# A change to a kernel

A Trainium2 kernel in raw Bass. Each change is traced through the code before it is run; then its result is given, and at the end why.

## The inputs

The reference program's inputs, by name, type and shape:

~~~text
L0_attn_x: float32 [1, 2048, 256]
L0_attn_w_aq: float32 [4, 4, 256, 128]
L0_attn_w_ak: float32 [4, 256, 128]
L0_attn_w_av: float32 [4, 256, 128]
L0_attn_w_ao: float32 [4, 4, 128, 256]
L0_ffn_w_cls: float32 [64, 256]
L0_ffn_bias: float32 [64]
L0_ffn_w_gate_up: float32 [32, 256, 256]
L0_ffn_w_down: float32 [32, 128, 256]
~~~

## The kernel

This version passes the check below. Parts that the changes do not touch are left out, as marked.

~~~python
from contextlib import ExitStack
import numpy as np
import concourse.bass as bass
from concourse import mybir
F32 = mybir.dt.float32
F32R = mybir.dt.float32r
F16 = mybir.dt.float16
BF16 = mybir.dt.bfloat16
I16 = mybir.dt.int16
U32 = mybir.dt.uint32
ALU = mybir.AluOpType
ACT = mybir.ActivationFunctionType
AX = mybir.AxisListType.X
P = 128
T, M = 2048, 256
NT = T // P
MC = M // P
E, Z, K, CAP = 32, 32, 8, 128
EZ = E + Z
FF = 128
G, H, D = 4, 4, 128
SLOT_SUB = 8
SLOT_HI = CAP // SLOT_SUB
# ... lines 24 to 32 stand in the diff
NOT_CHOSEN = 1000.0
class Steps:
    def __init__(self, eng, sem):
        self.eng, self.sem, self.n = eng, sem, 0
    def __call__(self, ins):
        ins.then_inc(self.sem, 1)
# ... lines 39 to 44 stand in the diff
    c = {}
    c["ident"] = ident = sb("ident", [P, P], F32)
    c["ident16"] = ident16 = sb("ident16", [P, P], BF16)
    c["before"] = before = sb("before", [P, P], BF16)
    c["ones16"] = ones16 = sb("ones16", [P, P], BF16)
# ... lines 50 to 58 left out
    c["zeros"] = zeros = sb("zeros", [P, ROW], F32)
    made = ctx.enter_context(nc.semaphore("const_made"))
    with nc.Block() as block:
        @block.sync
        def _(sp):
            for q in range(4):
                ts = slice(q * NT // 4, (q + 1) * NT // 4)
                sp.dma_start(x[:, ts, :], x_in.rearrange("(t p) m -> p t m", p=P)[:, ts, :]).then_inc(x_loaded[q], 16)
        @block.gpsimd
        def _(pool):
# ... lines 69 to 107 left out
def layernorm(dve, v, x, x_loaded, stats, mv, small, var_ready, root_done, xn, xn_ready):
    for t in range(NT):
        if x_loaded is not None and t % (NT // 4) == 0:
            dve.wait_ge(x_loaded[t // (NT // 4)], 16)
        v(dve.bn_stats(stats[:, t, :], x[:, t, :]))
    v.done()
    for t in range(NT):
        v(dve.bn_aggr(mv[:, t, :], stats[:, t, :]))
    v.done()
    var, root, inv, tmp = (small[:, i, :] for i in range(4))
    dve.tensor_scalar(var, mv[:, :, 1], EPS_LN, None, ALU.add).then_inc(var_ready, 1)
    dve.wait_ge(root_done, 1)
    v(dve.reciprocal(inv, root))
    v.done()
    v(dve.tensor_tensor(tmp, inv, inv, ALU.mult))
    v.done()
    v(dve.tensor_tensor(tmp, tmp, var, ALU.mult))
    v.done()
    v(dve.tensor_scalar(tmp, tmp, -0.5, 1.5, ALU.mult, ALU.add))
    v.done()
    v(dve.tensor_tensor(inv, inv, tmp, ALU.mult))
    v.done()
    for t in range(NT):
        ins = dve.tensor_scalar(xn[:, t, :], x[:, t, :], mv[:, t, 0:1], inv[:, t:t + 1],
# ... lines 132 to 143 stand in the diff
    token_acc = [acc_dram[a][0:T, :].rearrange("(t p) m -> p t m", p=P) for a in range(SUMS)]
    with top:
        xt_bank = [top.enter_context(nc.psum_tensor(f"{n}_xt{i}", [P, 512], F32)) for i in range(2)]
        lg = top.enter_context(nc.psum_tensor(f"{n}_lg", [P, NT, EZ], F32))
        slot_bank = [top.enter_context(nc.psum_tensor(f"{n}_slot{i}", [P, 512], F32)) for i in range(2)]
        gu_bank = [top.enter_context(nc.psum_tensor(f"{n}_gu{i}", [P, 512], F32)) for i in range(2)]
        y_bank = [lg[:, i * HALF:i * HALF + M // EZ, :].rearrange("p t e -> p (t e)") for i in range(2)]
        rank = slot_bank[0][:, :].rearrange("p (t e) -> p t e", t=NT)
        tok_index = sb("tok_index", [P, E], U32)
        wgu = sb("wgu", [P, E, MC, 2 * FF], F32)
        wd = sb("wd", [P, E, M], F32)
        rows = sb("rows", [P, ROWS_IN, ROW], F32)
# ... lines 156 to 158 left out
        ys = sb("ys", [P, ROWS_OUT, M], F32)
        lo16 = sb("lo16", [P, E, NT], I16)
        hi16 = sb("hi16", [P, E, NT], I16)
        hot_hi = sb("hot_hi", [P, 2, EG, SLOT_HI, NT], F16)
        hot_lo = sb("hot_lo", [P, EG, SLOT_SUB, NT], F16)
        vals = sb("vals", [P, 2, EG, SLOT_SUB, NT], F16)
        picked = sb("picked", [P, SLOT_SUB, EG], F32)
# ... lines 166 to 171 stand in the diff
        bias = sb("bias", [P, EZ], F32, early)
        stats = sb("stats", [P, NT, 6], F32, early)
        mv = sb("mv", [P, NT, 2], F32, early)
        small = sb("small", [P, 9, NT], F32, early)
        xn = sb("xn", [P, NT, M], F32, early)
        xn_t = sb("xn_t", [P, MC, T], F32, early)
        score = sb("score", [P, NT, EZ], F32, early)
        biased = sb("biased", [P, NT, EZ], F32, early)
# ... lines 180 to 197 stand in the diff
        acc_zeroed = sem("acc_zeroed")
        fetched = [sem(f"fetched{i}") for i in range(E // FETCH)]
        gathered = [sem(f"gathered{i}") for i in range(ROWS_IN)]
# ... lines 201 to 208 stand in the diff
            sp.dma_start(wcls_raw[:, :], w["cls"]).then_inc(w_loaded, 16)
            sp.dma_start(bias[:, :], w["bias"].rearrange("(a n) -> a n", a=1).to_broadcast([P, EZ])).then_inc(w_loaded, 16)
            sp.dma_start(row_dram[T:T + P, :], c["zeros"][:, :]).then_inc(spare_zeroed, 16)
            def fetch(i):
                es = slice(i * FETCH, (i + 1) * FETCH)
                sp.dma_start(wgu[:, es].rearrange("p e c f -> p (e c) f"),
                             w["gate_up"][es].rearrange("e (c p) f -> p (e c) f", p=P)).then_inc(fetched[i], 16)
                sp.dma_start(wd[:, es], w["down"][es].rearrange("e p m -> p e m")).then_inc(fetched[i], 16)
            fetch(0)
# ... lines 218 to 235 stand in the diff
        def _(pool):
            def gather(e):
                if e >= ROWS_IN:
                    pool.wait_ge(y_done, e - ROWS_IN + 1)
                if e % EG == 0:
                    pool.wait_ge(slots_ready, e // EG + 1)
                pool.indirect_dma_start(
# ... lines 243 to 257 stand in the diff
            for e in range(E):
                scatter(e)
                if e + ROWS_IN < E:
# ... lines 261 to 308 stand in the diff
                    act.wait_ge(act_ready, e - 1)
                nc.scalar.activation(gate[:, e % 2, :], gu_bank[e % 2][:, 0:CAP], ACT.Silu).then_inc(silu_done, 1)
# ... lines 311 to 317 stand in the diff
                if e < E:
                    silu(e)
                if e > 0:
                    weigh(e - 1)
        @block.tensor
        def _(pe):
            pe.wait_ge(w_loaded, 32)
            for ch in range(MC):
                ins = pe.transpose(lg[:, ch, :], wcls_raw[:, ch * P:(ch + 1) * P], c["ident"][0:EZ, 0:EZ])
            ins.then_inc(cls_banked, 1)
            def logits(q):
                pe.wait_ge(xt_copied, q + 1)
                for t in range(2 * q, 2 * q + 2):
                    for ch in range(MC):
                        ins = pe.matmul(lg[:, t, :], xn_t[:, ch, t * P:(t + 1) * P], wcls_t[:, ch, :],
                                        start=ch == 0, stop=ch == MC - 1)
# ... lines 334 to 341 stand in the diff
                    for ch in range(MC):
                        ins = pe.transpose(xt_bank[q % 2][:, (t * MC + ch) * P:(t * MC + ch + 1) * P],
                                           xn[:, 2 * q + t, ch * P:(ch + 1) * P], c["ident"][:, :])
                ins.then_inc(xt_banked, 1)
                if q == 1:
# ... lines 347 to 350 left out
            for h in range(2):
                ts = slice(h * HALF, (h + 1) * HALF)
                pe.wait_ge(mask_ready, h + 1)
                pe.matmul(rank[:, ts, :], c["before"][:, :], mask16[:, ts, 0:E], start=h == 0, stop=False,
                          skip_group_check=True)
                ins = pe.matmul(rank[:, ts, :], c["away16"][:, :], mask16[:, ts, 0:E], start=False, stop=False,
                                skip_group_check=True)
                for t in range(h * HALF, min((h + 1) * HALF, NT - 1)):
                    ins = pe.matmul(rank[:, t + 1:, :], c["ones16"][:, :],
                                    mask16[:, t:t + 1, 0:E].to_broadcast([P, NT - 1 - t, E]),
                                    start=False, stop=t == NT - 2, skip_group_check=True)
            ins.then_inc(rank_ready, 1)
            def pick(g):
                pe.wait_ge(group_ready, g + 1)
                if g == 1:
                    pe.wait_ge(pos_read, 1)
                if g >= 2:
                    pe.wait_ge(slots_ready, g - 1)
                for t in range(NT):
                    ins = pe.matmul(slot_bank[(g + 1) % 2][:, 0:EG * SLOT_SUB],
# ... lines 371 to 373 left out
                ins.then_inc(picked_ready, 1)
# ... lines 375 to 378 left out
            def turn(e):
                pe.wait_ge(gathered[e % ROWS_IN], 16 * (e // ROWS_IN + 1))
                if e >= 2:
                    pe.wait_ge(rt_copied, e - 1)
                for ch in range(MC):
                    ins = pe.transpose(xt_bank[e % 2][:, ch * P:(ch + 1) * P], rows[:, e % ROWS_IN, ch * P:(ch + 1) * P],
                                       c["ident"][:, :])
                ins.then_inc(rt_banked, 1)
            def gate_up(e):
                if e % FETCH == 0:
                    pe.wait_ge(fetched[e // FETCH], 32)
# ... lines 390 to 392 left out
                for half in range(2):
                    for ch in range(MC):
                        ins = pe.matmul(gu_bank[e % 2][:, half * CAP:(half + 1) * CAP],
                                        wgu[:, e, ch, half * FF:(half + 1) * FF], rows_t[:, e % 2, ch, :],
                                        start=ch == 0, stop=ch == MC - 1)
                ins.then_inc(gu_banked, 1)
# ... lines 399 to 408 left out
            for e in range(E + 1):
                if e < E:
                    gate_up(e)
                if e + 1 < E:
# ... lines 413 to 415 left out
                for g in range(2, NG):
                    if e == PICK_AT[g]:
                        pick(g)
                    if e == PLACE_AT[g]:
                        place(g)
# ... lines 421 to 454 stand in the diff
            def choose(h):
                hs = slice(h * HALF, (h + 1) * HALF)
                dve.wait_ge(logits_ready, h + 1)
                v(dve.tensor_reduce(big[:, hs], lg[:, hs, :], AX, ALU.max))
                v.done()
                dve.tensor_tensor(biased[:, hs, :], lg[:, hs, :], over(big[:, hs], EZ), ALU.subtract).then_inc(shifted, 1)
                dve.wait_ge(exp_done, h + 1)
                v(dve.tensor_reduce(den[:, hs], score[:, hs, :], AX, ALU.add))
# ... lines 463 to 470 stand in the diff
                for t in range(h * HALF, (h + 1) * HALF):
                    v(dve.max(top8[:, t, :], biased[:, t, :]))
                v.done()
                for t in range(h * HALF, (h + 1) * HALF):
# ... lines 475 to 504 stand in the diff
            v(dve.tensor_scalar(lo16[:, :, :], pos16[:, :, :], SLOT_SUB - 1, None, ALU.bitwise_and))
            v.done()
            v(dve.tensor_tensor(hi16[:, :, :], pos16[:, :, :], lo16[:, :, :], ALU.subtract))
            v.done()
            def mark_hi(g):
                es = slice(g * EG, (g + 1) * EG)
                if g >= 2:
                    dve.wait_ge(picked_ready, g - 1)
                v(dve.tensor_tensor(hot_hi[:, g % 2],
                                    hi16[:, es, :].unsqueeze(2).to_broadcast([P, EG, SLOT_HI, NT]),
                                    c["iota_hi"][:, :, :].unsqueeze(1).to_broadcast([P, EG, SLOT_HI, NT]), ALU.is_equal))
            def mark_lo(g):
                es = slice(g * EG, (g + 1) * EG)
# ... lines 518 to 521 left out
                dve.tensor_tensor(vals[:, g % 2], hot_lo[:, :, :, :],
                                  c["token"][:, :].unsqueeze(1).unsqueeze(1).to_broadcast([P, EG, SLOT_SUB, NT]),
                                  ALU.mult).then_inc(group_ready, 1)
                dve.wait_ge(group_ready, g + 1)
            def spread_out(g):
                dve.wait_ge(picked_ready, g + 1)
                v(dve.tensor_tensor(picked[:, :, :], slot_bank[(g + 1) % 2][:, 0:EG * SLOT_SUB].rearrange("p (e b) -> p b e", e=EG),
                                    c["own"][:, :].unsqueeze(1).to_broadcast([P, SLOT_SUB, EG]), ALU.mult))
                v.done()
                v(dve.tensor_reduce(summed[:, :], picked[:, :, :], AX, ALU.add))
                v.done()
                dve.tensor_tensor(spread[:, :, :], summed[:, :].unsqueeze(1).to_broadcast([P, SLOT_HI, SLOT_SUB]),
                                  c["same_hi"][:, :].unsqueeze(2).to_broadcast([P, SLOT_HI, SLOT_SUB]),
                                  ALU.mult).then_inc(spread_ready, 1)
            def index(g):
                dve.wait_ge(slots_banked, g + 1)
                got = slot_bank[(g + 1) % 2][:, 256:256 + EG]
                v(dve.tensor_scalar(filler[:, :], got, 0.0, c["spare"][:, :], ALU.is_equal, ALU.mult))
                v.done()
                dve.scalar_tensor_tensor(tok_index[:, g * EG:(g + 1) * EG], got, -1.0, filler[:, :],
# ... lines 542 to 550 stand in the diff
            def copy_rows(e):
                dve.wait_ge(rt_banked, e + 1)
                if e >= 2:
                    dve.wait_ge(gu_banked, e - 1)
                dve.tensor_copy(rows_t[:, e % 2], xt_bank[e % 2][:, 0:M].rearrange("p (c s) -> p c s", c=MC)).then_inc(rt_copied, 1)
            def gated(e):
                dve.wait_ge(silu_done, e + 1)
                if e >= 2:
                    dve.wait_ge(y_banked, e - 1)
                dve.tensor_tensor(act_t[:, e % 2, :], gate[:, e % 2, :], gu_bank[e % 2][:, CAP:2 * CAP],
                                  ALU.mult).then_inc(act_ready, 1)
            copy_rows(0)
            for e in range(E):
# ... lines 564 to 569 stand in the diff
                    if e == PICK_AT[g] - 1:
                        mark_lo(g)
                    if e == PLACE_AT[g] - 1:
# ... lines 573 to 587 stand in the diff
CHUNKS = NB * BLOCKS * (BLOCKS + 1) // 2
ITEMS = CHUNKS
ADDS = 2 * BLOCKS
SLOTS = 3
FLUSH = 1
LAG = 2
ROWS = NB * BLOCKS
def cut(sizes, first=0):
    return [range(first + sum(sizes[:q]), first + sum(sizes[:q + 1])) for q in range(len(sizes))]
BESIDE = (1, 1, 2, 4)
BESIDE_EDGE = (2, 1, 1, 1, 2, 1, 1, 1, 2, 1, 1, 2)
GROUPS = [cut((1, 1, 1, 1)), cut((2, 2, 2, 2)), cut((3, 3, 3, 3)), cut((3, 3, 2, 0), sum(BESIDE))]
STATS = 8
def chunk_no(a, ch):
    return sum(r // NB + 1 for r in range(a)) + ch
def item_no(i, j):
    return NB * i * (i + 1) // 2 + j
def head_plan():
    plan = []
    waiting = {"E": [], "N": [], "V": []}
    def flush_exp(n):
        for _ in range(min(n, len(waiting["E"]))):
            plan.append(waiting["E"].pop(0))
    def scores(a, nxt=0):
# ... lines 612 to 618 left out
        waiting["E"] += [("E", (a, ch), nxt) for ch in range(a // NB + 1)]
        waiting["N"].append(("N", (a,), nxt))
    def value(n):
        for _ in range(n):
# ... lines 623 to 627 left out
    def items(i, js):
        for m, j in enumerate(js):
# ... lines 630 to 633 left out
            if waiting["E"]:
# ... lines 635 to 653 left out
    saved = {k: list(v) for k, v in waiting.items()}
    def tail(kind):
        plan.clear()
        for k in waiting:
            waiting[k] = list(saved[k])
# ... lines 659 to 673 left out
        before = None
        at = 0
# ... lines 676 to 713 left out
        return list(plan)
    return body, {kind: tail(kind) for kind in ("next", "edge", "last")}
def opening_plan():
# ... lines 717 to 725 left out
    plan += [("U", (ch,), 0) for ch in range(BLOCKS)]
    plan += [("XV", (ch,), 0) for ch in range(BLOCKS)]
    plan += [("S", (q, 0), 0) for q in range(NB)]
    plan += [("E", (q, 0), 0) for q in range(NB)]
    plan += [("N", (q,), 0) for q in range(NB)]
# ... lines 731 to 737 stand in the diff
    def sem(name):
        return top.enter_context(nc.semaphore(f"at_{name}"))
    body, tails = head_plan()
    uses = {kind: bank_uses(body + tail) for kind, tail in tails.items()}
    last = [("T", (BLOCKS - 1, ROWS - 1)), ("R", (BLOCKS - 1, 0)), ("R", (BLOCKS - 1, 1))]
    assert all(len(u) % SLOTS == 0 and u[-SLOTS:] == last for u in uses.values())
    with top:
        s_bank = [top.enter_context(nc.psum_tensor(f"at_s{i}", [P, BW], F32)) for i in range(BLOCKS)]
        t_bank = [top.enter_context(nc.psum_tensor(f"at_t{i}", [P, BW], F32)) for i in range(SLOTS)]
        o_bank = top.enter_context(nc.psum_tensor("at_o", [P, BW], F32))
# ... lines 748 to 751 left out
        cos = sb("cos", [P, T], F32)
        sin = sb("sin", [P, T], F32)
# ... lines 754 to 761 left out
        wo_raw = sb("wo_raw", [P, M], F32)
        wo = sb("wo", [P, 2, M], F32R)
# ... lines 764 to 767 left out
        early = ExitStack()
        xn = sb("xn", [P, NT, M], F32, early)
        stats = sb("stats", [P, NT, 6], F32, early)
        mv = sb("mv", [P, NT, 2], F32, early)
        small = sb("small", [P, 4, NT], F32, early)
        early.close()
        prob = [sb("prob0", [P, NB, (BLOCKS - 1) * BW], F32), sb("prob1", [P, NB, BLOCKS * BW], F32)]
        step_v, var_ready, root_done, xn_ready, xt_banked, xt_hi, xt_lo = map(
            sem, ("step_v", "var_ready", "root_done", "xn_ready", "xt_banked", "xt_hi", "xt_lo"))
        tables_loaded, wq_loaded, wkv_loaded, wo_loaded = map(sem, ("tables_loaded", "wq_loaded", "wkv_loaded", "wo_loaded"))
        wq_split, wkv_split, wo_split, split_hi = map(sem, ("wq_split", "wkv_split", "wo_split", "split_hi"))
        x_banked, x_swapped, x_cos, x_sin, x_turned, x_hi, x_lo = map(
            sem, ("x_banked", "x_swapped", "x_cos", "x_sin", "x_turned", "x_hi", "x_lo"))
        u_banked, u_copied, v_banked, v_hi, v_lo = map(sem, ("u_banked", "u_copied", "v_banked", "v_hi", "v_lo"))
        s_banked, max_part, max_ready, exp_done, sum_part, inv_ready = map(
            sem, ("s_banked", "max_part", "max_ready", "exp_done", "sum_part", "inv_ready"))
        t_banked, t_hi, t_lo, pv_done, o_hi, o_lo, r_banked = map(
            sem, ("t_banked", "t_hi", "t_lo", "pv_done", "o_hi", "o_lo", "r_banked"))
        r_added = sem("r_added")
        XG = BLOCKS * (1 + H)
        def walk(eng, steps):
# ... lines 789 to 793 left out
            with eng.Fori(0, H - 1) as h:
# ... lines 795 to 801 left out
        def wait_bank(eng, kind, step, hh):
            n = uses[kind].index(step) - SLOTS
            before, back = (uses[kind][n], 0) if n >= 0 else (last[n], 1)
            if before[0] == "T":
                eng.wait_ge(t_lo, (hh - back) * ITEMS + item_no(*before[1]) + 2)
            else:
                eng.wait_ge(r_added, (hh - back) * ADDS + 2 * before[1][0] + before[1][1] + 3)
# ... lines 809 to 814 left out
        block = top.enter_context(nc.Block())
        @block.sync
        def _(sp):
            sp.dma_start(cos[:, :], cos_dram).then_inc(tables_loaded, 16)
            sp.dma_start(sin[:, :], sin_dram).then_inc(tables_loaded, 16)
            def load_kv(which, g):
                sp.dma_start(wkv_raw[:, :, :], w[which][g].rearrange("(c p) d -> p c d", p=P)).then_inc(wkv_loaded, 16)
            def load_q(hh):
                sp.dma_start(wq_raw[:, :, :], w["q"].rearrange("g h (c p) d -> (g h) p c d", p=P)[hh]).then_inc(wq_loaded, 16)
            def load_o(hh):
                sp.dma_start(wo_raw[:, :], w["o"].rearrange("g h d m -> (g h) d m")[hh]).then_inc(wo_loaded, 16)
# ... lines 826 to 831 stand in the diff
                sp.wait_ge(wq_split, hh + 1)
                load_q(hh + 1)
                sp.wait_ge(wo_split, hh + 1)
                load_o(hh + 1)
            with sp.Fori(0, G - 1) as g:
                with sp.Fori(0, H) as h:
                    load_next(g * H + h)
                sp.wait_ge(wkv_split, 2 * g + 2)
                load_kv("k", g + 1)
                sp.wait_ge(wkv_split, 2 * g + 3)
                load_kv("v", g + 1)
            with sp.Fori(0, H - 1) as h:
                load_next((G - 1) * H + h)
        @block.gpsimd
        def _(pool):
            pool.wait_ge(tables_loaded, 32)
            def steps(plan, kind, hh, g, h):
                for what, which, nxt in plan:
                    if what == "X":
                        n = chunk_at(kind, which[0], which[1], g, h, nxt)
                        r = which[1] % 2
                        cs = slice(which[1] * BW, (which[1] + 1) * BW)
                        pool.wait_ge(x_swapped, 2 * (n + 1))
                        pool.tensor_tensor(swapped[:, r, :], swapped[:, r, :], sin[:, cs], ALU.mult).then_inc(x_sin, 1)
                        pool.wait_ge(x_sin, n + 1)
                        pool.wait_ge(x_cos, n + 1)
                        pool.tensor_tensor(turned[:, r, :], turned[:, r, :], swapped[:, r, :], ALU.add).then_inc(x_turned, 1)
            walk(pool, steps)
        @block.scalar
        def _(act):
            act.wait_ge(var_ready, 1)
            nc.scalar.activation(small[:, 1, :], small[:, 0, :], ACT.Sqrt).then_inc(root_done, 1)
            for q in range(NT // 2):
                act.wait_ge(xt_banked, q + 1)
# ... lines 866 to 913 left out
        def _(pe):
            for q in range(NT // 2):
# ... lines 916 to 918 left out
                for t in range(2):
                    for ch in range(MC):
                        ins = pe.transpose(s_bank[q % BLOCKS][:, (t * MC + ch) * P:(t * MC + ch + 1) * P],
                                           xn[:, 2 * q + t, ch * P:(ch + 1) * P], c["ident"][:, :])
                ins.then_inc(xt_banked, 1)
            pe.wait_ge(xt_lo, NT // 2)
            PAIRS = ((0, 0), (0, 1), (1, 0))
            def steps(plan, kind, hh, g, h):
                for what, which, nxt in plan:
                    if what == "X":
# ... lines 929 to 941 left out
                        for m, (wi, xi) in enumerate(PAIRS):
                            for mc in range(MC):
                                ins = pe.matmul(s_bank[ch][:, :], ws[:, wi, mc, :], xt[:, xi, mc, ch * BW:(ch + 1) * BW],
                                                start=m == 0 and mc == 0, stop=m == 2 and mc == MC - 1)
                        ins.then_inc(x_banked, 1)
                    elif what == "U":
# ... lines 948 to 952 left out
                        for m, (wi, xi) in enumerate(PAIRS):
                            for mc in range(MC):
                                ins = pe.matmul(s_bank[ch][:, :], wkv[:, wi, mc, :], xt[:, xi, mc, ch * BW:(ch + 1) * BW],
                                                start=m == 0 and mc == 0, stop=m == 2 and mc == MC - 1)
                        ins.then_inc(u_banked, 1)
                    elif what == "XV":
                        ch, = which
                        pe.wait_ge(u_copied, (g + nxt) * BLOCKS + ch + 1)
                        for t in range(NB):
                            ins = pe.transpose(s_bank[ch][:, t * P:(t + 1) * P], vt[:, (ch * NB + t) * P:(ch * NB + t + 1) * P],
                                               c["ident"][:, :])
                        ins.then_inc(v_banked, 1)
                    elif what == "S":
# ... lines 966 to 979 left out
                        for m, (qi, ki) in enumerate(PAIRS):
                            ins = pe.matmul(out, qt[:, qi, a * P:(a + 1) * P], kt[:, ki, ch * BW:ch * BW + width],
                                            start=m == 0, stop=m == 2 and ch < i)
                        if ch == i:
                            ins = pe.matmul(score_bank(a, ch)[:, width - P:width], c["ident16"][:, :], c["future"][:, :],
                                            start=False, stop=True)
                        ins.then_inc(s_banked, 1)
                    elif what == "T":
# ... lines 988 to 992 left out
                        for r in range(max(j - NB * i, 0), NB):
                            ins = pe.transpose(bank[:, r * P:(r + 1) * P],
                                               prob[i % 2][:, r, j * P:(j + 1) * P], c["ident"][:, :])
                        ins.then_inc(t_banked, 1)
                    elif what == "V":
# ... lines 998 to 1005 left out
                        for m, (vi, pi) in enumerate(PAIRS):
                            ins = pe.matmul(o_bank[:, c0:], vv[:, vi, j, :], pt[:, slot, pi, c0:],
                                            start=m == 0 and j == 0, stop=m == 2 and j == NB * (i + 1) - 1)
                        ins.then_inc(pv_done, 1)
                    elif what == "R":
# ... lines 1011 to 1017 left out
                        for t in range(2):
                            tt = half * 2 + t
                            for m, (oi, wi) in enumerate(PAIRS):
                                ins = pe.matmul(bank[:, t * M:(t + 1) * M], ot[:, oi, tt * P:(tt + 1) * P],
                                                wo[:, wi, :], start=m == 0, stop=m == 2)
                        ins.then_inc(r_banked, 1)
            walk(pe, steps)
        @block.vector
        def _(dve):
            v = Steps(dve, step_v)
            dve.engine_nop().then_inc(o_lo, 1)
            dve.engine_nop().then_inc(r_banked, 1)
            dve.engine_nop().then_inc(t_lo, 1)
            dve.engine_nop().then_inc(r_added, 2)
            dve.engine_nop().then_inc(x_hi, 2)
            dve.engine_nop().then_inc(x_lo, 2)
            layernorm(dve, v, x, None, stats, mv, small, var_ready, root_done, xn, xn_ready)
            for q in range(NT // 2):
                dve.wait_ge(xt_hi, q + 1)
                cols = slice(q * 2 * P, (q + 1) * 2 * P)
                dve.tensor_tensor(xt[:, 1, :, cols].rearrange("p c (t j) -> p t c j", t=2),
                                  s_bank[q % BLOCKS][:, :].rearrange("p (t c j) -> p t c j", t=2, c=MC),
                                  xt[:, 0, :, cols].bitcast(F32).rearrange("p c (t j) -> p t c j", t=2),
                                  ALU.subtract).then_inc(xt_lo, 1)
            def split(parts, raw, done, count):
                dve.tensor_copy(parts[:, 0], raw).then_inc(split_hi, 1)
                dve.wait_ge(split_hi, count)
                dve.tensor_tensor(parts[:, 1], raw, parts[:, 0].bitcast(F32), ALU.subtract).then_inc(done, 1)
            def steps(plan, kind, hh, g, h):
                for what, which, nxt in plan:
# ... lines 1048 to 1070 left out
                    elif what == "X":
# ... lines 1072 to 1076 left out
                        dve.tensor_tensor(turned[:, r, :], s_bank[which[1]][:, :], cos[:, cs], ALU.mult).then_inc(x_cos, 1)
                    elif what == "Y":
# ... lines 1079 to 1082 left out
                        dve.tensor_tensor(dst[:, 1, cs], turned[:, which[1] % 2, :], dst[:, 0, cs].bitcast(F32),
                                          ALU.subtract).then_inc(x_lo, 1)
                    elif what == "XV":
                        ch, = which
                        dve.wait_ge(v_hi, (g + nxt) * BLOCKS + ch + 1)
                        dve.tensor_tensor(vv[:, 1, ch * NB:(ch + 1) * NB, :], s_bank[ch][:, :].rearrange("p (t d) -> p t d", t=NB),
                                          vv[:, 0, ch * NB:(ch + 1) * NB, :].bitcast(F32), ALU.subtract).then_inc(v_lo, 1)
                    elif what == "S":
# ... lines 1091 to 1096 left out
                        ins = dve.tensor_reduce(out, score_bank(a, ch)[:, 0:width], AX, ALU.max, negate=n == 1)
                        ins.then_inc(max_part if n > 1 else max_ready, 1)
# ... lines 1099 to 1102 left out
                    elif what == "N":
# ... lines 1104 to 1108 left out
                        if n > 1:
                            dve.tensor_reduce(row_sum[:, st, 0:1], row_sum[:, st, 0:n], AX, ALU.add).then_inc(sum_part, 1)
                            dve.wait_ge(sum_part, (hh + nxt) * (ROWS - NB) + a - NB + 1)
                        dve.reciprocal(inv_sum[:, a:a + 1], row_sum[:, st, 0:1]).then_inc(inv_ready, 1)
                    elif what == "T":
# ... lines 1114 to 1117 left out
                        dve.tensor_tensor(pt[:, slot, 1, c0:], t_bank[bank_of(kind, (what, which))][:, c0:],
                                          pt[:, slot, 0, c0:].bitcast(F32), ALU.subtract).then_inc(t_lo, 1)
                    elif what == "O":
                        dve.wait_ge(o_hi, hh * BLOCKS + which[0] + 1)
                        dve.tensor_tensor(ot[:, 1, :], o_bank[:, :], ot[:, 0, :].bitcast(F32), ALU.subtract).then_inc(o_lo, 1)
                    elif what == "R":
# ... lines 1124 to 1129 left out
                        for t in range(2):
                            ins = dve.scalar_tensor_tensor(x[:, tt + t, :], bank[:, t * M:(t + 1) * M], inv_sum[:, tt + t:tt + t + 1],
                                                           x[:, tt + t, :], ALU.mult, ALU.add)
                        ins.then_inc(r_added, 1)
            walk(dve, steps)
def program(nc, x_in, w_aq, w_ak, w_av, w_ao, w_cls, bias, w_gate_up, w_down, cos, sin, out):
    with ExitStack() as ctx:
        x = ctx.enter_context(nc.sbuf_tensor("x", [P, NT, M], F32))
        x_loaded = [ctx.enter_context(nc.semaphore(f"x_loaded{q}")) for q in range(4)]
# ... lines 1139 to 1147 stand in the diff
def rotation_tables():
    half = D // 2
    freqs = np.power(np.float32(10000.0), -np.arange(half, dtype=np.float32) / np.float32(half)).astype(np.float32)
    angles = (np.arange(T, dtype=np.float32)[:, None] * freqs[None, :]).astype(np.float64)
    scale = D ** -0.25
    cos, sin = np.cos(angles).T * scale, np.sin(angles).T * scale
    return (np.ascontiguousarray(np.concatenate([cos, cos]).astype(np.float32)),
            np.ascontiguousarray(np.concatenate([-sin, sin]).astype(np.float32)))
def kernel(**inputs):
# ... lines 1157 to 1162 left out
    cos, sin = rotation_tables()
    laid = {**{name: inputs[name] for name in _INS}, "cos": cos, "sin": sin}
# ... lines 1165 to 1174 left out
~~~

## The check

Each version is built for the chip and then run in the instruction-level simulator with its race detector on. The run must end, and the outputs must be finite and agree with the reference within bounds. A version can fail by a data race, a semaphore race, a deadlock, NaN or inf, wrong values, a read of memory that it has not written, or a refusal by the build. The simulator fills memory that was never written with NaN and refuses most reads of bytes that still belong to an earlier tile. The race detector takes semaphore waits and drains, with what follows from them, as order. Queue order serves between TensorE's matmuls and transposes, except in the row-tile case below; on another engine it does not order a compute instruction's write after an earlier compute instruction's read, whatever the distance. It also counts as data races, when nothing orders them, two engines on one PSUM bank and 32-partition quadrant, reads included; two matmuls from different row tiles of one tiling mode into one bank and quadrant; and two Pool instructions in which different Q7 cores both read or both write the same 16 partitions, the cores being counted from each operand's start partition. A wait on an engine's compute instruction covers its earlier compute instructions. Most reads of SBUF or PSUM bytes last written under another tensor's name are refused, padding included.

## Change 1, to the kernel above

~~~diff
--- before.py
+++ after.py
@@ -24,9 +24,11 @@
 EG = P // SLOT_HI
 NG = E // EG
 HALF = NT // 2
-ROWS_IN, ROWS_OUT = 4, 4
+ROWS_IN, ROWS_OUT = 12, 4
 FETCH = 4
 SUMS = 2
+SUM_OF = [0 if e % 2 == 0 and e < E - 2 else 1 for e in range(E)]
+ON_ACT = tuple(range(2, NT, 4))
 ROW = M + E
 ROWS_DRAM = T + P
 EPS_LN, EPS_W, SCALE_W = 1e-5, 1e-20, 1.5
@@ -39,6 +41,17 @@
         self.n += 1
     def done(self):
         self.eng.wait_ge(self.sem, self.n)
+class Signals:
+    def __init__(self, nc, ctx):
+        self.nc, self.ctx, self.of = nc, ctx, {}
+    def __call__(self, name):
+        if name not in self.of:
+            self.of[name] = self.ctx.enter_context(self.nc.semaphore(f"ffn_{name}"))
+        return self.of[name]
+    def numbers(self):
+        nums = sorted(s.num for s in self.of.values())
+        assert nums == list(range(nums[0], nums[-1] + 1))
+        return range(nums[0], nums[-1] + 1)
 def constants(nc, ctx, x, x_in, x_loaded):
     def sb(name, shape, dt):
         return ctx.enter_context(nc.sbuf_tensor(name, shape, dt))
@@ -132,12 +145,10 @@
                                 ALU.subtract, ALU.mult)
         if t % (NT // 4) == NT // 4 - 1:
             ins.then_inc(xn_ready, 1)
-def ffn(nc, n, c, x, x_loaded, w, out):
+def ffn(nc, n, c, sem, x, x_loaded, w, out):
     top = ExitStack()
     def sb(name, shape, dt, ctx=top):
         return ctx.enter_context(nc.sbuf_tensor(f"{n}_{name}", shape, dt))
-    def sem(name):
-        return top.enter_context(nc.semaphore(f"{n}_{name}"))
     row_dram = nc.dram_tensor(f"{n}_row_dram", (ROWS_DRAM, ROW), F32, kind="Internal").ap()
     acc_dram = [nc.dram_tensor(f"{n}_acc_dram{a}", (ROWS_DRAM, M), F32, kind="Internal").ap() for a in range(SUMS)]
     token_rows = row_dram[0:T, :].rearrange("(t p) m -> p t m", p=P)
@@ -166,6 +177,7 @@
         summed = sb("summed", [P, SLOT_SUB], F32)
         spread = sb("spread", [P, SLOT_HI, SLOT_SUB], F16)
         filler = sb("filler", [P, EG], F32)
+        factor = sb("factor", [P, NT], F32)
         early = ExitStack()
         wcls_raw = sb("wcls_raw", [EZ, M], F32, early)
         wcls_t = sb("wcls_t", [P, MC, EZ], F32, early)
@@ -180,18 +192,17 @@
         left = sb("left", [P, NT, EZ], F32, early)
         top8 = sb("top8", [P, NT, K], F32, early)
         mask16 = sb("mask16", [P, NT, EZ], BF16, early)
-        weight = sb("weight", [P, NT, E], F32, early)
         pos16 = sb("pos16", [P, E, NT], I16, early)
         early.close()
         acc = sb("acc", [P, SUMS, NT, M], F32)
         w_loaded, step_v, var_ready, root_done, scale_ready = map(
             sem, ("w_loaded", "step_v", "var_ready", "root_done", "scale_ready"))
-        xn_even, xn_odd, xn_stored, xt_banked, xt_copied = map(
-            sem, ("xn_even", "xn_odd", "xn_stored", "xt_banked", "xt_copied"))
+        xn_act, xn_dve, xn_stored, xt_banked, xt_copied = map(
+            sem, ("xn_act", "xn_dve", "xn_stored", "xt_banked", "xt_copied"))
         cls_banked, cls_copied, logits_ready, shifted, exp_done = map(
             sem, ("cls_banked", "cls_copied", "logits_ready", "shifted", "exp_done"))
-        mask_ready, rank_ready, pos_read, weight_ready, weight_stored = map(
-            sem, ("mask_ready", "rank_ready", "pos_read", "weight_ready", "weight_stored"))
+        mask_ready, rank_ready, pos_read, score_ready, score_stored, factor_ready = map(
+            sem, ("mask_ready", "rank_ready", "pos_read", "score_ready", "score_stored", "factor_ready"))
         group_ready, picked_ready, spread_ready, slots_banked, slots_ready = map(
             sem, ("group_ready", "picked_ready", "spread_ready", "slots_banked", "slots_ready"))
         spare_zeroed = sem("spare_zeroed")
@@ -201,8 +212,17 @@
         scattered = [sem(f"scattered{i}") for i in range(SUMS)]
         rt_banked, rt_copied, gu_banked, silu_done, act_ready, y_banked, y_done = map(
             sem, ("rt_banked", "rt_copied", "gu_banked", "silu_done", "act_ready", "y_banked", "y_done"))
-        acc_loaded = [sem(f"acc_loaded{q}") for q in range(4)]
-        x_added, stored = sem("x_added"), sem("stored")
+        acc_loaded = [[sem(f"acc{a}_loaded{q}") for q in range(4)] for a in range(SUMS)]
+        x_added = [sem(f"x_added{a}") for a in range(SUMS)]
+        stored = sem("stored")
+        def landed(e):
+            return 16 * SUM_OF[:e + 1].count(SUM_OF[e])
+        def xn_by_act(tiles):
+            return sum(t < tiles for t in ON_ACT)
+        def wait_xn(eng, tiles):
+            if xn_by_act(tiles):
+                eng.wait_ge(xn_act, xn_by_act(tiles))
+            eng.wait_ge(xn_dve, tiles - xn_by_act(tiles))
         block = top.enter_context(nc.Block())
         @block.sync
         def _(sp):
@@ -218,18 +238,28 @@
             for a in range(SUMS):
                 sp.dma_start(acc_dram[a].rearrange("(p t) m -> p t m", p=P),
                              c["zeros"][:, 0:M].unsqueeze(1).to_broadcast([P, ROWS_DRAM // P, M])).then_inc(acc_zeroed, 16)
-            for i in range(1, E // FETCH):
-                fetch(i)
-            for a in range(SUMS):
-                sp.wait_ge(scattered[a], 16 * (E // SUMS))
             for q in range(4):
                 ts = slice(q * NT // 4, (q + 1) * NT // 4)
-                for a in range(SUMS):
-                    sp.dma_start(acc[:, a, ts, :], token_acc[a][:, ts, :]).then_inc(acc_loaded[q], 16)
+                wait_xn(sp, (q + 1) * NT // 4)
+                sp.dma_start(token_rows[:, ts, 0:M], xn[:, ts, :]).then_inc(xn_stored, 16)
+            fetch(1)
+            for h in range(2):
+                hs = slice(h * HALF, (h + 1) * HALF)
+                sp.wait_ge(score_ready, h + 1)
+                sp.dma_start(token_rows[:, hs, M:ROW], score[:, hs, 0:E]).then_inc(score_stored, 16)
+            for i in range(2, E // FETCH):
+                sp.wait_ge(gu_banked, (i - 2) * FETCH + 1)
+                fetch(i)
+            sp.wait_ge(factor_ready, 1)
+            for a in range(SUMS):
+                sp.wait_ge(scattered[a], 16 * SUM_OF.count(a))
+                for q in range(4):
+                    ts = slice(q * NT // 4, (q + 1) * NT // 4)
+                    sp.dma_start(acc[:, a, ts, :], token_acc[a][:, ts, :]).then_inc(acc_loaded[a][q], 16)
             if out is not None:
                 for q in range(4):
                     ts = slice(q * NT // 4, (q + 1) * NT // 4)
-                    sp.wait_ge(x_added, q + 1)
+                    sp.wait_ge(x_added[SUMS - 1], q + 1)
                     sp.dma_start(out.rearrange("(t p) m -> p t m", p=P)[:, ts, :], x[:, ts, :]).then_inc(stored, 16)
                 sp.wait_ge(stored, 4 * 16)
         @block.gpsimd
@@ -243,15 +273,16 @@
                     out=rows[:, e % ROWS_IN, :], out_offset=None, in_=row_dram,
                     in_offset=bass.IndirectOffsetOnAxis(tok_index[:, e:e + 1], 0)).then_inc(gathered[e % ROWS_IN], 16)
             def scatter(e):
+                a = SUM_OF[e]
                 pool.wait_ge(y_done, e + 1)
-                if e >= SUMS:
-                    pool.wait_ge(scattered[e % SUMS], 16 * (e // SUMS))
+                if a in SUM_OF[:e]:
+                    pool.wait_ge(scattered[a], landed(e) - 16)
                 pool.indirect_dma_start(
-                    out=acc_dram[e % SUMS], out_offset=bass.IndirectOffsetOnAxis(tok_index[:, e:e + 1], 0),
-                    in_=ys[:, e % ROWS_OUT, :], in_offset=None, compute_op=ALU.add).then_inc(scattered[e % SUMS], 16)
+                    out=acc_dram[a], out_offset=bass.IndirectOffsetOnAxis(tok_index[:, e:e + 1], 0),
+                    in_=ys[:, e % ROWS_OUT, :], in_offset=None, compute_op=ALU.add).then_inc(scattered[a], 16)
             pool.wait_ge(spare_zeroed, 16)
             pool.wait_ge(xn_stored, 64)
-            pool.wait_ge(weight_stored, 16)
+            pool.wait_ge(score_stored, 32)
             for e in range(ROWS_IN):
                 gather(e)
             pool.wait_ge(acc_zeroed, 16 * SUMS)
@@ -261,48 +292,31 @@
                     gather(e + ROWS_IN)
         @block.scalar
         def _(act):
-            def normalize(h):
-                hs = slice(h * HALF, (h + 1) * HALF)
-                act.wait_ge(var_ready, h + 1)
-                nc.scalar.activation(small[:, 1, hs], small[:, 0, hs], ACT.Sqrt).then_inc(root_done, 1)
-                act.wait_ge(scale_ready, h + 1)
-                for t in range(h * HALF, (h + 1) * HALF, 2):
-                    nc.scalar.activation(xn[:, t, :], x[:, t, :], ACT.Identity, bias=small[:, 8, t:t + 1],
-                                         scale=small[:, 2, t:t + 1]).then_inc(xn_even, 1)
+            def normalize(t):
+                nc.scalar.activation(xn[:, t, :], x[:, t, :], ACT.Identity, bias=small[:, 8, t:t + 1],
+                                     scale=small[:, 2, t:t + 1]).then_inc(xn_act, 1)
             def evict(q):
                 act.wait_ge(xt_banked, q + 1)
                 nc.scalar.activation(
                     xn_t[:, :, q * 2 * P:(q + 1) * 2 * P].rearrange("p c (t j) -> p t c j", t=2),
                     xt_bank[q % 2][:, :].rearrange("p (t c j) -> p t c j", t=2, c=MC), ACT.Copy).then_inc(xt_copied, 1)
-            def store(q):
-                ts = slice(q * NT // 4, (q + 1) * NT // 4)
-                act.wait_ge(xn_even, 2 * (q + 1))
-                act.wait_ge(xn_odd, 2 * (q + 1))
-                act.dma_start(token_rows[:, ts, 0:M], xn[:, ts, :]).then_inc(xn_stored, 16)
             def exponent(h):
                 hs = slice(h * HALF, (h + 1) * HALF)
                 act.wait_ge(shifted, h + 1)
                 nc.scalar.activation(score[:, hs, :], biased[:, hs, :], ACT.Exp).then_inc(exp_done, 1)
+            act.wait_ge(var_ready, 1)
+            nc.scalar.activation(small[:, 1, :], small[:, 0, :], ACT.Sqrt).then_inc(root_done, 1)
             act.wait_ge(cls_banked, 1)
             nc.scalar.activation(wcls_t[:, :, :], lg[:, 0:MC, :], ACT.Copy).then_inc(cls_copied, 1)
-            normalize(0)
-            evict(0)
-            evict(1)
-            store(0)
-            evict(2)
-            evict(3)
-            store(1)
-            normalize(1)
-            evict(4)
-            evict(5)
-            store(2)
+            act.wait_ge(scale_ready, 1)
+            normalize(ON_ACT[0])
+            normalize(ON_ACT[1])
+            for q in range(NT // 2):
+                evict(q)
+                if q < 2:
+                    normalize(ON_ACT[q + 2])
             exponent(0)
-            evict(6)
-            evict(7)
-            store(3)
             exponent(1)
-            act.wait_ge(weight_ready, 1)
-            act.dma_start(token_rows[:, :, M:ROW], weight[:, :, :]).then_inc(weight_stored, 16)
             def silu(e):
                 act.wait_ge(gu_banked, e + 1)
                 if e >= 2:
@@ -311,7 +325,7 @@
             def weigh(e):
                 act.wait_ge(y_banked, e + 1)
                 if e >= ROWS_OUT:
-                    act.wait_ge(scattered[e % SUMS], 16 * ((e - ROWS_OUT) // SUMS + 1))
+                    act.wait_ge(scattered[SUM_OF[e - ROWS_OUT]], landed(e - ROWS_OUT))
                 nc.scalar.activation(ys[:, e % ROWS_OUT, :], y_bank[e % 2], ACT.Copy,
                                      scale=rows[:, e % ROWS_IN, M + e:M + e + 1]).then_inc(y_done, 1)
             for e in range(E + 1):
@@ -334,8 +348,7 @@
                 if q % (HALF // 2) == HALF // 2 - 1:
                     ins.then_inc(logits_ready, 1)
             for q in range(NT // 2):
-                pe.wait_ge(xn_even, q + 1)
-                pe.wait_ge(xn_odd, q + 1)
+                wait_xn(pe, 2 * q + 2)
                 if q >= 2:
                     pe.wait_ge(xt_copied, q - 1)
                 for t in range(2):
@@ -421,34 +434,34 @@
         @block.vector
         def _(dve):
             v = Steps(dve, step_v)
-            def normalize(h):
-                ts = range(h * HALF, (h + 1) * HALF)
-                hs = slice(h * HALF, (h + 1) * HALF)
+            var, root, inv, tmp = (small[:, i, :] for i in range(4))
+            for q in range(4):
+                ts = range(q * NT // 4, (q + 1) * NT // 4)
+                if x_loaded is not None:
+                    dve.wait_ge(x_loaded[q], 16)
                 for t in ts:
-                    if x_loaded is not None and t % (NT // 4) == 0:
-                        dve.wait_ge(x_loaded[t // (NT // 4)], 16)
                     v(dve.bn_stats(stats[:, t, :], x[:, t, :]))
                 v.done()
                 for t in ts:
                     v(dve.bn_aggr(mv[:, t, :], stats[:, t, :]))
-                v.done()
-                var, root, inv, tmp = (small[:, i, hs] for i in range(4))
-                dve.tensor_scalar(var, mv[:, hs, 1], EPS_LN, None, ALU.add).then_inc(var_ready, 1)
-                dve.wait_ge(root_done, h + 1)
-                v(dve.reciprocal(inv, root))
-                v.done()
-                v(dve.tensor_tensor(tmp, inv, inv, ALU.mult))
-                v.done()
-                v(dve.tensor_tensor(tmp, tmp, var, ALU.mult))
-                v.done()
-                v(dve.tensor_scalar(tmp, tmp, -0.5, 1.5, ALU.mult, ALU.add))
-                v.done()
-                v(dve.tensor_tensor(inv, inv, tmp, ALU.mult))
-                v.done()
-                dve.scalar_tensor_tensor(small[:, 8, hs], mv[:, hs, 0], -1.0, inv, ALU.mult, ALU.mult).then_inc(scale_ready, 1)
-                for t in ts[1::2]:
-                    dve.tensor_scalar(xn[:, t, :], x[:, t, :], mv[:, t, 0:1], small[:, 2, t:t + 1],
-                                      ALU.subtract, ALU.mult).then_inc(xn_odd, 1)
+            v.done()
+            dve.tensor_scalar(var, mv[:, :, 1], EPS_LN, None, ALU.add).then_inc(var_ready, 1)
+            dve.wait_ge(root_done, 1)
+            v(dve.reciprocal(inv, root))
+            v.done()
+            v(dve.tensor_tensor(tmp, inv, inv, ALU.mult))
+            v.done()
+            v(dve.tensor_tensor(tmp, tmp, var, ALU.mult))
+            v.done()
+            v(dve.tensor_scalar(tmp, tmp, -0.5, 1.5, ALU.mult, ALU.add))
+            v.done()
+            v(dve.tensor_tensor(inv, inv, tmp, ALU.mult))
+            v.done()
+            dve.scalar_tensor_tensor(small[:, 8, :], mv[:, :, 0], -1.0, inv, ALU.mult, ALU.mult).then_inc(scale_ready, 1)
+            for t in range(NT):
+                if t not in ON_ACT:
+                    dve.tensor_scalar(xn[:, t, :], x[:, t, :], mv[:, t, 0:1], inv[:, t:t + 1],
+                                      ALU.subtract, ALU.mult).then_inc(xn_dve, 1)
             big, den, chosen, zero_w = (small[:, i, :] for i in range(4, 8))
             def over(a, width):
                 return a.unsqueeze(2).to_broadcast([P, a.shape[1], width])
@@ -463,8 +476,8 @@
                 v.done()
                 v(dve.reciprocal(den[:, hs], den[:, hs]))
                 v.done()
-                v(dve.tensor_tensor(score[:, hs, :], score[:, hs, :], over(den[:, hs], EZ), ALU.mult))
-                v.done()
+                dve.tensor_tensor(score[:, hs, :], score[:, hs, :], over(den[:, hs], EZ), ALU.mult).then_inc(score_ready, 1)
+                dve.wait_ge(score_ready, h + 1)
                 v(dve.tensor_tensor(biased[:, hs, :], score[:, hs, :],
                                     bias[:, :].unsqueeze(1).to_broadcast([P, HALF, EZ]), ALU.add))
                 v.done()
@@ -475,30 +488,28 @@
                     v(dve.match_replace(left[:, t, :], top8[:, t, :], biased[:, t, :], -3e38))
                 v.done()
                 dve.tensor_tensor(mask16[:, hs, :], biased[:, hs, :], left[:, hs, :], ALU.not_equal).then_inc(mask_ready, 1)
-            normalize(0)
-            normalize(1)
             dve.wait_ge(w_loaded, 32)
             choose(0)
             choose(1)
-            dve.wait_ge(mask_ready, 2)
-            v(dve.tensor_tensor(score[:, :, :], score[:, :, :], mask16[:, :, :], ALU.mult))
-            v.done()
-            v(dve.tensor_reduce(chosen, score[:, :, :], AX, ALU.add))
-            v(dve.tensor_reduce(zero_w, score[:, :, E:EZ], AX, ALU.add))
-            v.done()
-            v(dve.tensor_scalar(chosen, chosen, EPS_W, None, ALU.add))
-            v.done()
-            v(dve.reciprocal(chosen, chosen))
-            v.done()
-            v(dve.tensor_scalar(chosen, chosen, SCALE_W, None, ALU.mult))
-            v.done()
-            v(dve.tensor_tensor(zero_w, zero_w, chosen, ALU.mult))
-            v.done()
-            v(dve.scalar_tensor_tensor(zero_w, zero_w, 1.0, chosen, ALU.add, ALU.mult))
-            v.done()
-            v(dve.tensor_scalar(zero_w, zero_w, 0.5, None, ALU.mult))
-            v.done()
-            dve.tensor_tensor(weight[:, :, :], score[:, :, 0:E], over(zero_w, E), ALU.mult).then_inc(weight_ready, 1)
+            def weight_factor():
+                dve.wait_ge(mask_ready, 2)
+                dve.wait_ge(score_stored, 32)
+                v(dve.tensor_tensor(score[:, :, :], score[:, :, :], mask16[:, :, :], ALU.mult))
+                v.done()
+                v(dve.tensor_reduce(chosen, score[:, :, :], AX, ALU.add))
+                v(dve.tensor_reduce(zero_w, score[:, :, E:EZ], AX, ALU.add))
+                v.done()
+                v(dve.tensor_scalar(chosen, chosen, EPS_W, None, ALU.add))
+                v.done()
+                v(dve.reciprocal(chosen, chosen))
+                v.done()
+                v(dve.tensor_scalar(chosen, chosen, SCALE_W, None, ALU.mult))
+                v.done()
+                v(dve.tensor_tensor(zero_w, zero_w, chosen, ALU.mult))
+                v.done()
+                v(dve.scalar_tensor_tensor(zero_w, zero_w, 1.0, chosen, ALU.add, ALU.mult))
+                v.done()
+                dve.tensor_scalar(factor[:, :], zero_w, 0.5, None, ALU.mult).then_inc(factor_ready, 1)
             dve.wait_ge(rank_ready, 1)
             dve.tensor_scalar(pos16[:, :, :], rank.rearrange("p t e -> p e t"), NOT_CHOSEN, None, ALU.add).then_inc(pos_read, 1)
             dve.wait_ge(pos_read, 1)
@@ -542,9 +553,9 @@
                                          ALU.add, ALU.add).then_inc(slots_ready, 1)
             mark_hi(0)
             mark_lo(0)
+            mark_hi(1)
             spread_out(0)
             index(0)
-            mark_hi(1)
             mark_lo(1)
             spread_out(1)
             index(1)
@@ -564,6 +575,8 @@
                 if e + 1 < E:
                     copy_rows(e + 1)
                 gated(e)
+                if e == FACTOR_AT:
+                    weight_factor()
                 for g in range(2, NG):
                     if e == PICK_AT[g] - 2:
                         mark_hi(g)
@@ -573,15 +586,19 @@
                         spread_out(g)
                     if e == PLACE_AT[g]:
                         index(g)
-            for q in range(4):
-                ts = slice(q * NT // 4, (q + 1) * NT // 4)
-                dve.wait_ge(acc_loaded[q], 16 * SUMS)
-                for a in range(SUMS):
-                    v(dve.tensor_tensor(x[:, ts, :], x[:, ts, :], acc[:, a, ts, :], ALU.add))
-                    v.done()
-                dve.engine_nop().then_inc(x_added, 1)
-PICK_AT = {2: 3, 3: 9}
-PLACE_AT = {2: 5, 3: 11}
+            dve.wait_ge(factor_ready, 1)
+            for a in range(SUMS):
+                for q in range(4):
+                    dve.wait_ge(acc_loaded[a][q], 16)
+                    for t in range(q * NT // 4, (q + 1) * NT // 4):
+                        ins = dve.scalar_tensor_tensor(x[:, t, :], acc[:, a, t, :], factor[:, t:t + 1], x[:, t, :],
+                                                       ALU.mult, ALU.add)
+                    ins.then_inc(x_added[a], 1)
+                if a + 1 < SUMS:
+                    dve.wait_ge(x_added[a], 4)
+PICK_AT = {2: 2, 3: 6}
+PLACE_AT = {2: 4, 3: 8}
+FACTOR_AT = 10
 NB = 4
 BW = NB * P
 BLOCKS = T // BW
@@ -731,7 +748,7 @@
     return plan
 def bank_uses(plan):
     return [s[:2] for s in plan if s[0] in ("T", "R")]
-def attention(nc, c, x, w, cos_dram, sin_dram):
+def attention(nc, c, ffn_signals, x, w, cos_dram, sin_dram):
     top = ExitStack()
     def sb(name, shape, dt, ctx=top):
         return ctx.enter_context(nc.sbuf_tensor(f"at_{name}", shape, dt))
@@ -826,6 +843,7 @@
             load_kv("k", 0)
             load_q(0)
             load_o(0)
+            sp.sem_clear(ffn_signals)
             sp.wait_ge(wkv_split, 1)
             load_kv("v", 0)
             def load_next(hh):
@@ -1139,9 +1157,10 @@
         c = constants(nc, ctx, x, x_in[0], x_loaded)
         wf = {"cls": w_cls, "bias": bias, "gate_up": w_gate_up, "down": w_down}
         wa = {"q": w_aq, "k": w_ak, "v": w_av, "o": w_ao}
-        ffn(nc, "ffn1", c, x, x_loaded, wf, None)
-        attention(nc, c, x, wa, cos, sin)
-        ffn(nc, "ffn2", c, x, None, wf, out[0])
+        signals = Signals(nc, ctx)
+        ffn(nc, "ffn1", c, signals, x, x_loaded, wf, None)
+        attention(nc, c, signals.numbers(), x, wa, cos, sin)
+        ffn(nc, "ffn2", c, signals, x, None, wf, out[0])
 _INS = ["L0_attn_x", "L0_attn_w_aq", "L0_attn_w_ak", "L0_attn_w_av", "L0_attn_w_ao",
         "L0_ffn_w_cls", "L0_ffn_bias", "L0_ffn_w_gate_up", "L0_ffn_w_down"]
 _OUTS = [((1, T, M), "float32")]
~~~

### Trace

1. Hunks in order.
 - Constants: `ROWS_IN` 4 to 12; `SUM_OF` and `ON_ACT` (2, 6, 10, 14) added.
 - `Signals`: one set of FFN semaphores held in `ctx` for both `ffn` calls.
 - `ffn` allocations: `factor` added, early `weight` removed; semaphores renamed; `acc_loaded` and `x_added` now per sum.
 - SP: now stores `xn` and `score`, paces `fetch`, loads `acc` per sum.
 - Pool: scatter by `SUM_OF`, `score_stored` 32 replaces `weight_stored`.
 - ACT: one Sqrt, four normalized tiles, all evictions before both exponents.
 - PE: `wait_xn`.
 - DVE: unsplit layernorm, `score_ready`, `weight_factor` at expert 10, `mark_hi(1)` earlier, new final sum, earlier PICK/PLACE.
 - `attention`: `sp.sem_clear(ffn_signals)`; `program`: wiring.

2. Space. `rows` grows by 8*288*4 = 9216 B. Bytes per partition:
 - `wgu` 65536, `wd` 32768, `rows` 13824, together 112128.
 - The hidden lines 156-158 must hold `rows_t`, `gate` and `act_t`; in F32 these are 2048+1024+1024, giving 116224.
 - `ys` 4096, `lo16`+`hi16` 2048, `hot_hi` 8192, `hot_lo` 2048, `vals` 4096: 136704.
 - `picked`, `summed`, `spread`, `filler`, `factor`, `tok_index` add 768: 137472.
 - Early: 1024+512+256+384+128+576+16384+16384+4096*3+512+2048+1024 = 51520, giving 188992. `x` brings 205376.
 - Constants: visible ones 2432; the others named in use total about 1.4 KB. The result is near 209200.
 The Trainium skill (SBUF) gives about 208 KiB, 212992 B, usable. It fits with about 3.7 KB spare, unless the hidden constants are larger than their uses suggest.

3. `acc` lies over the early region: 32768 B reach past `small` and `xn` (which end at 19264) into `xn_t`, short of `score` at 35648. Can a load of `acc` land while `weight_factor` still uses `small` rows 6 and 7? SP waits `factor_ready` 1 first, and that covers all earlier DVE work. `xn` is read by SP's own stores; Pool waited `xn_stored` 64 before any gather, and SP waits `scattered[0]` 240, which follows. ACT's and PE's early reads precede `y_done`. Ordered.

4. `xn` counts. For PE q=0, two tiles: no ACT tile, `xn_dve` 2 (tiles 0, 1). q=1: `xn_act` 1, `xn_dve` 3 (0, 1, 3). q=2: 1 and 5. q=7: 4 and 12. DVE goes through ascending tiles outside `ON_ACT`, so each count names the right tiles. SP quarter 0 waits 1 and 3. ACT does tiles 2 and 6, `evict(0)`, tile 10, `evict(1)`, tile 14; `evict(1)` needs only tiles 0 to 3. No cycle.

5. Layernorm on DVE: each quarter has `v.done()` between `bn_stats` and `bn_aggr`, and one `v.done()` follows the last aggregate. `var` reaches ACT by `var_ready`; DVE waits `root_done`, so its own `var` is also ordered for the later multiply. ACT reads `small` rows 2 and 8 after `scale_ready`. Each dependent step has its wait.

6. `score`. Exp writes it, DVE multiplies it in place after `exp_done`, increments `score_ready` and waits h+1 before reading it. SP stores the half after the same value. Could `weight_factor` overwrite `score` while a store reads it? It waits `score_stored` 32, both stores complete. It also waits `mask_ready` 2. Pool gathers only after 32 as well, and two DMAs total exactly 32. Closed by those waits.

7. Values. Formerly rows carried score*mask*factor; now they carry raw score, and the final sum multiplies by `factor[:, t:t+1]`. Only masked tokens are gathered for an expert, and the factor depends on the token alone, so it can be taken outside the sum. Spare rows in `row_dram` are zero. The final instruction is `acc*factor + x`; [P,1] scalar, one partition start, legal.

8. `SUM_OF`: sum 0 gets experts 0, 2, ..., 28 (15), sum 1 gets the odd ones and 30 (17). Scatter 0 and 1 wait for no earlier scatter. e=16: `landed` 144, wait 128. e=30: earlier in sum 1 are 15, wait 240; e=31 waits 256. Only one accumulate per sum is in flight, so no wait can be met by a mixture. `weigh(31)` reuses the slot of 27: sum 1, 14th, wait 224. SP waits 240 and 272.

9. Gathers. Slot 0 is used by 0, 12, 24; `gather(12)` waits `y_done` 1, and that follows both PE's transpose and ACT's scale read of slot 0. `turn(24)` waits 48 and `turn(12)` 32; the second gather cannot start before PE consumed the first. Does `gather(8)` in the opening loop hang? It needs `slots_ready` 2, from `index(1)`, before DVE's expert loop; it depends on no scatter. `gather(16)` follows `scatter(4)` and needs `index(2)` at e=4.

10. Groups. g=2: mark_hi e=0, mark_lo e=1, pick e=2, spread e=3, place and index e=4. g=3: 4, 5, 6, 7, 8. `pick(2)` waits `slots_ready` 1 before writing `slot_bank[1]`; `pick(3)` waits 2 before `slot_bank[0]`. At e=4 `index(2)` precedes `mark_hi(3)`. PE's expert 2 reaches `pick(2)` needing DVE's e=1 work, which needs only `turn(2)` and `gate_up(1)`, earlier on PE. `mark_hi(1)` writes the other `hot_hi` half, and `group_ready` 2 covers it. PE lines 375-378, 399-408 and 413-415 are left out; the spacing pick to place is unchanged.

11. SP pacing: `fetch(2)` waits `gu_banked` 1, `fetch(7)` waits 21 while expert 28 is the first user. `factor_ready` comes at expert 10 and needs `score_stored`, issued before. No loop.

12. Final sum: a=0 increments `x_added[0]` once per quarter; DVE waits 4 before a=1 reads `x`. Output stores wait `x_added[1]` q+1. The old trailing `v.done()` is gone, so is attention's first `bn_stats` of `x` ordered? Only the block's end stands between. Attention's last `r_added` write of `x` likewise ends without a trailing printed wait before the second FFN reads it, which supports the block end as the order.

13. Clearing. At the end of the first FFN every DMA semaphore has been waited to its total, among them fetched, gathered, scattered, both score stores and all `acc_loaded`. `x_added[1]` is raised by DVE only. SP clears inside attention, between the block ends of the two neighbours; no attention wait uses an FFN semaphore. `Steps` restarts from zero, matching. `numbers()` asserts contiguity, and `ffn` creates its signals consecutively. About 70 FFN semaphores plus some 45 for attention stay under the 256 on the core, of which some are reserved.

14. Forecast: no fault found. The riskiest new access is the reuse of FFN semaphores, closed by `sp.sem_clear(ffn_signals)` between two blocks; next is the SBUF total with its small margin. A pass is expected.

Verdict before the run: it passes the check (chance of passing: 80 in 100).

### Result

The version failed with a semaphore race.

~~~text
SemaphoreRace: Pool (I-10420) drains, which waits for semaphore $149 ffn_gathered8 to reach 64, the software DGE's count for the DMAs it queued on it, but the semaphore is at 32 after being decremented or cleared without a dma_reset: on hardware Pool is still waiting (dma_reset the semaphore before clearing it).
~~~

## Trying a fix

The message sets two numbers of `ffn_gathered8` apart: the software DGE has queued increments up to 64, while the semaphore stands at 32. With `ROWS_IN` 12, slot 8 serves experts 8 and 20, so each `ffn` call adds 2*16 = 32, and two calls queue 64. The semaphore comes from `Signals`, one set for both calls, and the added `sp.sem_clear(ffn_signals)` zeroes it between them. That clear lowers the semaphore but not the DGE's count, so Pool's drain would wait on. Step 13 asked only whether the clear was ordered. `scattered` has the same slip. The repair must keep semaphores of Pool's DMAs out of the cleared range. Per-call semaphores held in `top`, as before the change, do so; allocating them after `stored` keeps `numbers()` contiguous.

~~~diff
--- before.py
+++ after.py
@@ -209,6 +209,4 @@
         acc_zeroed = sem("acc_zeroed")
         fetched = [sem(f"fetched{i}") for i in range(E // FETCH)]
-        gathered = [sem(f"gathered{i}") for i in range(ROWS_IN)]
-        scattered = [sem(f"scattered{i}") for i in range(SUMS)]
         rt_banked, rt_copied, gu_banked, silu_done, act_ready, y_banked, y_done = map(
             sem, ("rt_banked", "rt_copied", "gu_banked", "silu_done", "act_ready", "y_banked", "y_done"))
@@ -216,4 +214,6 @@
         x_added = [sem(f"x_added{a}") for a in range(SUMS)]
         stored = sem("stored")
+        gathered = [top.enter_context(nc.semaphore(f"{n}_gathered{i}")) for i in range(ROWS_IN)]
+        scattered = [top.enter_context(nc.semaphore(f"{n}_scattered{i}")) for i in range(SUMS)]
         def landed(e):
             return 16 * SUM_OF[:e + 1].count(SUM_OF[e])
~~~

The cleared range then holds only semaphores raised by engines and by SP's DMAs, and each call's gathers and scatters count from their own zero, as the waits expect. Fourteen semaphores per call leave the shared set, 54 remain, and even without reuse the total stays below the 256 on the core, of which some are reserved. The shared set is still allocated in one run. The remaining risk is a second fault behind this one, such as another complaint about the clear or a race late in the second call. Chance of passing: 80 in 100.

The patched version passed the check.

The run confirms the cure: `gathered` and `scattered` leave the cleared range, in a version not run on a chip. It gives up sharing those 14 semaphores; no order is added and no other printed place needs mending. "The repair must keep" is too strong, since the message itself allows a `dma_reset` before the clear. "Step 13 asked only" is false: it also checked totals, contiguity and the semaphore count.

## Why change 1 failed

The deciding rule comes from the message: this drain of Pool waits for the software DGE's own count, so a semaphore that counts Pool's queued DMAs and is used again should, by the message, get a `dma_reset` before it is cleared. Before change 1, `sem` made every semaphore per call under an `{n}_` name, and no printed line cleared them. By the message's account, Pool would still be waiting on hardware, a hang.

The trace in hindsight. Step 13 went wrong. Its totals hold for these semaphores: `turn(20)` waits `gathered[8]` at 32, and SP waits `scattered` at 240 and 272. But it treated the semaphore's value as the only state, assuming that a clear after the last wait leaves nothing behind. It never asked which engine queued each DMA in the cleared range.

The printed code showed the difference: `gathered` and `scattered` are incremented by `pool.indirect_dma_start`, while `fetched`, `acc_loaded` and `stored` belong to `sp.dma_start`. SP runs the clear, and no `dma_reset` is printed. The need for a reset is not in the printed description of the check; the message is the first to state it.

Step 14 named the right line as the riskiest and then closed it by its position between two blocks, which orders the clear but does nothing for the count.

Step 12 backed its block-end ordering partly with attention's similar ending, an analogy rather than a proof. The patched version keeps that ordering and passes.

To carry over. When a change clears or decrements semaphores that are used again, list which of them count DMAs queued by Pool. A value already waited to its total does not make that safe, since by the message the software DGE's own count stays until a `dma_reset`.
